# A change to a kernel

A Trainium2 kernel in Tile for eight cores. Each change is traced through the code before it is run; then its result is given, and at the end why.

## The reference

~~~python
import numpy as np
import jax
import jax.numpy as jnp
def _softmax(x, axis=-1):
    return jax.nn.softmax(x, axis=axis)
def _gelu(x):
    return jax.nn.gelu(x, approximate=True)
def _silu(x):
    return jax.nn.silu(x)
def _sigmoid(x):
    return jax.nn.sigmoid(x)
def _layernorm(x, axis=-1, eps=1e-05):
    m = jnp.mean(x, axis=axis, keepdims=True)
    v = jnp.var(x, axis=axis, keepdims=True)
    return (x - m) / jnp.sqrt(v + eps)
def _scatter_add(tgt, idx, src, axis=0):
    return tgt.at[idx].add(src)
def _segment_sum(src, seg, n):
    return jax.ops.segment_sum(src, seg, n)
kernel_name = 'mk_macaron_d1_jaxref_r4_5ff95c'
def setup_float32(seed: int=0):
    np.random.seed(seed)
    _w = jnp.asarray
    def _L0_attn_setup():
        import jax, jax.numpy as jnp
        import numpy as np
        CHUNK = 32
        key = jax.random.key(0)
        ks = jax.random.split(key, 7)
        B, T, D = (4, 2048, 256)
        s = 1.0 / np.sqrt(D)
        return {'x': jax.random.normal(ks[0], (B, T, D), jnp.float32), 'W_q': jax.random.normal(ks[1], (D, D), jnp.float32) * s, 'W_k': jax.random.normal(ks[2], (D, D), jnp.float32) * s, 'W_v': jax.random.normal(ks[3], (D, D), jnp.float32) * s, 'W_g': jax.random.normal(ks[4], (D, D), jnp.float32) * s, 'W_o': jax.random.normal(ks[5], (D, D), jnp.float32) * s, 'log_decay': jax.random.normal(ks[6], (D,), jnp.float32) * 0.1}
    _L0_attn_in = _L0_attn_setup()
    def _L0_ffn_setup():
        import jax, jax.numpy as jnp
        import numpy as np
        B, N, D = (4, 1024, 256)
        E, S, F = (16, 64, 512)
        DO = 256
        EPS = 1e-05
        def _layernorm(x, g, b):
            mu = jnp.mean(x, axis=-1, keepdims=True)
            var = jnp.mean(jnp.square(x - mu), axis=-1, keepdims=True)
            return (x - mu) * jax.lax.rsqrt(var + EPS) * g + b
        key = jax.random.key(0)
        ks = jax.random.split(key, 8)
        d = {'x': jax.random.normal(ks[0], (B, N, D), dtype=jnp.float32), 'norm_g': jnp.ones((D,), jnp.float32), 'norm_b': jnp.zeros((D,), jnp.float32), 'slot_g': jnp.ones((D,), jnp.float32), 'slot_b': jnp.zeros((D,), jnp.float32), 'scale': jnp.ones((1,), jnp.float32), 'slot_embeds': jax.random.normal(ks[1], (E, S, D), jnp.float32) / np.sqrt(D), 'Wg': jax.random.normal(ks[2], (E, D, F), jnp.float32) * np.sqrt(2.0 / (D + F)), 'bg': jnp.zeros((E, F), jnp.float32), 'Wu': jax.random.normal(ks[3], (E, D, F), jnp.float32) * np.sqrt(2.0 / (D + F)), 'bu': jnp.zeros((E, F), jnp.float32), 'Wd': jax.random.normal(ks[4], (E, F, DO), jnp.float32) * np.sqrt(2.0 / (F + DO)), 'bd': jnp.zeros((E, DO), jnp.float32)}
        return d
    _L0_ffn_in = _L0_ffn_setup()
    _d = {'L0_attn_x': _L0_attn_in['x'], 'L0_attn_W_q': _L0_attn_in['W_q'], 'L0_attn_W_k': _L0_attn_in['W_k'], 'L0_attn_W_v': _L0_attn_in['W_v'], 'L0_attn_W_g': _L0_attn_in['W_g'], 'L0_attn_W_o': _L0_attn_in['W_o'], 'L0_attn_log_decay': _L0_attn_in['log_decay'], 'L0_ffn_norm_g': _L0_ffn_in['norm_g'], 'L0_ffn_norm_b': _L0_ffn_in['norm_b'], 'L0_ffn_slot_g': _L0_ffn_in['slot_g'], 'L0_ffn_slot_b': _L0_ffn_in['slot_b'], 'L0_ffn_scale': _L0_ffn_in['scale'], 'L0_ffn_slot_embeds': _L0_ffn_in['slot_embeds'], 'L0_ffn_Wg': _L0_ffn_in['Wg'], 'L0_ffn_bg': _L0_ffn_in['bg'], 'L0_ffn_Wu': _L0_ffn_in['Wu'], 'L0_ffn_bu': _L0_ffn_in['bu'], 'L0_ffn_Wd': _L0_ffn_in['Wd'], 'L0_ffn_bd': _L0_ffn_in['bd']}
    _x0 = _d['L0_attn_x']
    _d['L0_attn_x'] = jax.random.normal(jax.random.fold_in(jax.random.key(0), 1), (4, 2048, 256), dtype=_x0.dtype)
    del _x0
    return _d
def reference_float32(L0_attn_x, L0_attn_W_q, L0_attn_W_k, L0_attn_W_v, L0_attn_W_g, L0_attn_W_o, L0_attn_log_decay, L0_ffn_norm_g, L0_ffn_norm_b, L0_ffn_slot_g, L0_ffn_slot_b, L0_ffn_scale, L0_ffn_slot_embeds, L0_ffn_Wg, L0_ffn_bg, L0_ffn_Wu, L0_ffn_bu, L0_ffn_Wd, L0_ffn_bd):
    def _L0_attn_ref(x, W_q, W_k, W_v, W_g, W_o, log_decay):
        import jax, jax.numpy as jnp
        import numpy as np
        CHUNK = 32
        B, T, D = x.shape
        C = CHUNK
        nc = T // C
        Q = x @ W_q.T
        K = x @ W_k.T
        V = x @ W_v.T
        decay = jax.lax.stop_gradient(jax.nn.sigmoid(log_decay[0]))
        pos = jnp.arange(C, dtype=x.dtype)
        diff = pos[:, None] - pos[None, :]
        mask = jnp.where(diff >= 0, decay ** diff, jnp.zeros((), x.dtype))
        Qc = Q.reshape(B, nc, C, D)
        Kc = K.reshape(B, nc, C, D)
        Vc = V.reshape(B, nc, C, D)
        S = jnp.einsum('bncd,bnkd->bnck', Qc, Kc) * mask
        O = jnp.einsum('bnck,bnkd->bncd', S, Vc).reshape(B, T, D)
        gate = jax.nn.sigmoid(x @ W_g.T)
        out = gate * O @ W_o.T + x
        return out
    def _L0_ffn_ref(x, norm_g, norm_b, slot_g, slot_b, scale, slot_embeds, Wg, bg, Wu, bu, Wd, bd):
        import jax, jax.numpy as jnp
        import numpy as np
        B, N, D = (4, 1024, 256)
        E, S, F = (16, 64, 512)
        DO = 256
        EPS = 1e-05
        def _layernorm(x, g, b):
            mu = jnp.mean(x, axis=-1, keepdims=True)
            var = jnp.mean(jnp.square(x - mu), axis=-1, keepdims=True)
            return (x - mu) * jax.lax.rsqrt(var + EPS) * g + b
        x = _layernorm(x, norm_g, norm_b)
        se = _layernorm(slot_embeds, slot_g, slot_b) * scale
        logits = jnp.einsum('bnd,esd->bnes', x, se)
        dispatch = jax.nn.softmax(logits, axis=1)
        combine = jax.nn.softmax(logits.reshape(x.shape[0], x.shape[1], -1), axis=-1)
        slots = jnp.einsum('bnd,bnes->besd', x, dispatch)
        gate = jax.nn.gelu(jnp.einsum('besd,edf->besf', slots, Wg) + bg[None, :, None, :], approximate=False)
        up = jnp.einsum('besd,edf->besf', slots, Wu) + bu[None, :, None, :]
        eout = jnp.einsum('besf,efo->beso', gate * up, Wd) + bd[None, :, None, :]
        eout = eout.reshape(eout.shape[0], -1, eout.shape[-1])
        return jnp.einsum('bns,bso->bno', combine, eout)
    x = L0_attn_x
    x = x + 0.5 * _L0_ffn_ref(_layernorm(x, axis=-1), L0_ffn_norm_g, L0_ffn_norm_b, L0_ffn_slot_g, L0_ffn_slot_b, L0_ffn_scale, L0_ffn_slot_embeds, L0_ffn_Wg, L0_ffn_bg, L0_ffn_Wu, L0_ffn_bu, L0_ffn_Wd, L0_ffn_bd)
    x = x + _L0_attn_ref(_layernorm(x, axis=-1), L0_attn_W_q, L0_attn_W_k, L0_attn_W_v, L0_attn_W_g, L0_attn_W_o, L0_attn_log_decay)
    x = x + 0.5 * _L0_ffn_ref(_layernorm(x, axis=-1), L0_ffn_norm_g, L0_ffn_norm_b, L0_ffn_slot_g, L0_ffn_slot_b, L0_ffn_scale, L0_ffn_slot_embeds, L0_ffn_Wg, L0_ffn_bg, L0_ffn_Wu, L0_ffn_bu, L0_ffn_Wd, L0_ffn_bd)
    return x
_drawn_inputs = setup_float32
def setup_float32(seed=0):
    import zlib
    import numpy as np
    out = dict(_drawn_inputs(seed))
    spreads = {'L0_ffn_norm_g': (1.0, 0.2),
     'L0_ffn_norm_b': (0.0, 0.1),
     'L0_ffn_slot_g': (1.0, 0.2),
     'L0_ffn_slot_b': (0.0, 0.1),
     'L0_ffn_bg': (0.0, 0.1),
     'L0_ffn_bu': (0.0, 0.1),
     'L0_ffn_bd': (0.0, 0.1)}
    factors = {}
    for name, (base, spread) in spreads.items():
        noise = np.random.default_rng([zlib.crc32(name.encode()), seed]).standard_normal(out[name].shape)
        drawn = base * np.exp(spread * noise) if base else spread * noise
        out[name] = jnp.asarray(drawn.astype(out[name].dtype))
    for name, factor in factors.items():
        out[name] = (out[name] * factor).astype(out[name].dtype)
    return out
def setup_inputs():
    return {k: jnp.asarray(v).astype(jnp.bfloat16) for k, v in setup_float32(0).items()}
def reference(**inputs):
    out = reference_float32(**{k: v.astype(jnp.float32) for k, v in inputs.items()})
    return jax.tree.map(lambda v: v.astype(jnp.bfloat16), out)
~~~

## The kernel

This version passes the check below. Parts that the changes do not touch are left out, as marked.

~~~python
import concourse.bass as bass
import numpy as np
from contextlib import contextmanager
import concourse.tile as tile
from concourse import mybir
from concourse.libnrt import get_dma_mask_from_physical, logical_to_physical_core_id
from concourse.libnrt import PhysicalAddress
ACT = mybir.ActivationFunctionType
OP = mybir.AluOpType
AX = mybir.AxisListType
F32 = mybir.dt.float32
BF = mybir.dt.bfloat16
ENG = mybir.EngineType
D = 256
NT = 8
EPS = 1e-5
HOP = 0.16
LOOK = 0.1
NCH = 8
def input_shard_spec():
    ab = ("core_a", "core_b")
    return {
        "L0_attn_x": (ab, "hbm", None),
        "L0_ffn_Wg": ("hbm", None, None),
        "L0_ffn_Wu": ("hbm", None, None),
        "L0_ffn_Wd": ("hbm", None, None),
        "L0_ffn_bg": ("hbm", None),
        "L0_ffn_bu": ("hbm", None),
        "L0_ffn_bd": ("hbm", None),
    }
def _peer(arm, rank):
    base = arm.logical - arm.logical % 8
    phys = logical_to_physical_core_id(base + rank, arm.node_id_4)
    pa = PhysicalAddress.from_phys(phys)
    mask = get_dma_mask_from_physical(arm.pa.phys, phys)
    return dict(pid=pa.pnc, routing_id=pa.rid, dma_engine_mask=mask)
class _Op:
    __slots__ = ("eng", "fn", "dur", "lat", "deps", "idx", "start", "end", "prio", "succ", "nb")
def _is_ap(v):
    return hasattr(v, "tensor") and hasattr(v, "ap") and hasattr(v, "offset")
# ... lines 41 to 49 left out
    idx = np.zeros(1, dtype=np.int64)
    for st, n in dims[1:]:
        idx = (idx[:, None] + st * np.arange(n)[None, :]).reshape(-1)
    idx = np.unique(idx + off) * sz // 2
    if sz == 4:
        idx = np.concatenate([idx, idx + 1])
    return ap.tensor.name, p0 // 32, (p0 + np_ - 1) // 32, idx
class _Eng:
    def __init__(self, rec, name, real):
        self._r, self._n, self._e = rec, name, real
    def __getattr__(self, m):
        real = getattr(self._e, m)
        def call(*a, **k):
            self._r.record(self._n, m, real, a, k)
        return call
class _Rec:
    def __init__(self, tc):
        nc = tc.nc
        self.tc = tc
        self.ops = []
        self.last = {}
        self._grp = None
        self.V = _Eng(self, "DVE", nc.vector)
        self.S = _Eng(self, "ACT", nc.scalar)
        self.P = _Eng(self, "POOL", nc.gpsimd)
        self.T = _Eng(self, "PE", nc.tensor)
        self.Y = _Eng(self, "SP", nc.sync)
    def _state(self, name):
        if name not in self.last:
            self.last[name] = ({}, {})
        return self.last[name]
# ... lines 81 to 84 left out
        name, q0, q1, idx = b
        wr, rd = self._state(name)
# ... lines 87 to 98 left out
    def op(self, eng, fn, reads=(), writes=(), dur=0.1, lat=0.0, nb=0):
        o = _Op()
        o.eng, o.fn, o.dur, o.lat, o.nb = eng, fn, dur, lat, nb
        o.deps, o.idx, o.succ = set(), len(self.ops), []
        self.ops.append(o)
        for r in reads:
            self._touch(o, r, False)
        for w in writes:
            self._touch(o, w, True)
        o.deps.discard(o.idx)
        return o
# ... lines 110 to 169 left out
    def group(self):
        self._grp = []
        yield
        g, self._grp = self._grp, None
        def go():
            for c in g:
                c[0]()
        self.op("PE", go, [r for c in g for r in c[1]], [w for c in g for w in c[2]],
                sum(c[3] for c in g), g[-1][4])
    @staticmethod
    def _hop(o, q):
        if o.nb:
            return 0.0
        if o.eng == q.eng:
            return 0.0 if o.eng == "PE" else 0.13
        return HOP + o.lat
    def schedule(self):
# ... lines 187 to 198 left out
        free = {}
        left = [len(o.deps) for o in ops]
        avail = {}
        ready = {}
        for o in ops:
            if not left[o.idx]:
                ready.setdefault(o.eng, []).append((0.0, o.idx))
        done = 0
        order = []
        dma = 0.0
        while done < len(ops):
            best = None
            for e, lst in ready.items():
                if not lst:
                    continue
                f = free.get(e, 0.0)
                t = max(f, min(r for r, _ in lst))
                if best is None or t < best[0]:
                    best = (t, e)
            t, e = best
            lst = ready[e]
            cand = [(-ops[i].prio, i, r) for r, i in lst if r <= t + LOOK]
            _, i, r = min(cand)
            t = max(t, r)
            lst.remove((r, i))
# ... lines 224 to 227 left out
            if o.nb:
                dma = max(dma, o.end + 0.7) + o.nb / 345e3
                fin = dma + (0.9 if e in ("SP", "ACT") else 0.1)
            order.append(i)
            done += 1
# ... lines 233 to 238 left out
        self.est = max(o.end for o in ops)
        return order
    def run(self):
        order = self.schedule()
        E = ENG
        with self.tc.manual_schedule(engines={E.PE, E.Activation, E.DVE, E.Pool, E.SP}):
            for i in order:
                self.ops[i].fn()
def kernel(tc, ins, outs):
    with tc.sbuf_pool(name="const", bufs=1) as cp, \
         tc.psum_pool(name="ps", bufs=1) as pp:
        _body(tc, ins, outs, cp, pp)
def _body(tc, ins, outs, cp, pp):
    nc = tc.nc
    ins = {k: v[:] for k, v in ins.items()}
    out = outs[0][:]
    slsend = [cp.tile([128, 4, 130], mybir.dt.int32, name="slsend")] * 2
    slrecv = [cp.tile([128, 4, 130], mybir.dt.int32, name=f"slrecv{k}") for k in range(2)]
    eown = [cp.tile([128, 4, 256], BF, name="eown")] * 2
    erecv = [cp.tile([128, 4, 256], BF, name=f"erecv{k}") for k in range(2)]
    orecv = cp.tile([128, NCH, 7, NT // NCH, 256], BF, name="orecv")
    osend = cp.tile([128, NT, D], BF, name="sb")
    wTh = [cp.tile([128, 516], mybir.dt.int32, name=f"wTh{k}") for k in range(2)]
    with tc.collective(
        replica_groups=[list(range(8))],
        shared_outs=[t[:] for t in slrecv + erecv] + [orecv[:], wTh[0][:]],
        sems=7 + NCH,
    ) as cc:
        R = _Rec(tc)
        _main(tc, nc, R, ins, out, cp, pp, cc, list(cc.sems),
              slsend, slrecv, eown, erecv, orecv, osend, wTh)
        R.run()
def _main(tc, nc, R, ins, out, cp, pp, cc, sems, slsend, slrecv, eown, erecv, orecv, osend, wTh):
    V, S, P, T, Y = R.V, R.S, R.P, R.T, R.Y
    rots = {}
    def rot(name, shape, dt, n):
        if name not in rots:
            rots[name] = [[cp.tile(shape, dt, name=f"{name}{k}") for k in range(n)], 0]
        r = rots[name]
        r[1] += 1
        return r[0][(r[1] - 1) % n]
    def const(name, shape, dt):
        return cp.tile(shape, dt, name=name)
    ps = pp.tile([128, 8, 512], F32, name="ps")
    def bank(b, lo=0, hi=512):
        return ps[:, b, lo:hi]
    def bank2(b):
        return ps[:, b:b + 2, :].rearrange("p b c -> p (b c)")
    def bankh(b, lo=0, hi=1024):
        return ps[:, b, :].bitcast(BF)[:, lo:hi]
    qn = {}
    def quarter(b):
        q = qn.get(b, 0)
        qn[b] = q + 1
        return bankh(b, (q % 4) * 256, (q % 4) * 256 + 256)
    def swap(dst, src, sem):
        box = {}
        def send():
            for arm in tc.SwitchCoreId([ENG.Pool], n=128):
                rank = arm.logical % 8
                to = _peer(arm, rank ^ 1)
                cc.remote_dma(dst, src, remote_sem=sem, **to)
                box["inc"] = bin(to["dma_engine_mask"]).count("1")
        def wait():
            cc.wait_inc(sem, box["inc"], acquire=[dst])
        s = R.op("POOL", send, [src], [], 0.5, 0.0, src.nbytes())
        w = R.op("POOL", wait, [src], [dst], 0.05)
        w.deps.add(s.idx)
        return s
    xb = const("xb", [128, NT, D], BF)
    xv = ins["L0_attn_x"].flatten_outer_dims().rearrange("(i p) d -> p i d", p=128)
    for lo, hi in ((0, 2), (2, 5), (5, 8)):
        Y.dma_start(xb[:, lo:hi, :], xv[:, lo:hi, :])
    rows = const("rows", [128, 4, D], BF)
    scl = const("scl", [128, 1], BF)
    S.dma_start(scl[:], ins["L0_ffn_scale"].unsqueeze(0).broadcast_to([128, 1]))
    for k, nm in ((0, "slot_g"), (2, "norm_g"), (3, "norm_b"), (1, "slot_b")):
        S.dma_start(rows[:, k, :], ins["L0_ffn_" + nm].unsqueeze(0).broadcast_to([128, D]))
    sb = osend
    sev = ins["L0_ffn_slot_embeds"].flatten_outer_dims()
    def load_se():
        pid = nc.sync.partition_id()
        own = nc.sync.snap((pid % 2) * 512)
        nc.sync.dma_start(sb[:, 0:4, :],
                          sev[bass.ds(own, 512), :].rearrange("(i p) d -> p i d", p=128))
    R.op("SP", load_se, [], [sb[:, 0:4]], 1.5, 0.0, 262144)
    ldt = const("ldt", [128, 1], BF)
    Y.dma_start(ldt[:], ins["L0_attn_log_decay"][0:1].unsqueeze(0).broadcast_to([128, 1]))
    gbr = const("gbr", [4, 128], BF)
    for q, nm in enumerate(["norm_g", "norm_b"]):
        Y.dma_start(gbr[2 * q:2 * q + 2, :], ins["L0_ffn_" + nm].rearrange("(k p) -> k p", p=128))
    bdt = const("bdt", [128, 4, D], BF)
    bdv = ins["L0_ffn_bd"].rearrange("(j e) d -> e j d", e=2)
    for e in range(2):
        Y.dma_start(bdt[64 * e:64 * e + 64], bdv[e:e + 1].broadcast_to([64, 4, D]))
    bgu = const("bgu", [128, 2, 4, 128], BF)
    P.memset(bgu[:], 0.0)
    wat = {}
    for nm in ["W_q", "W_k", "W_v", "W_g", "W_o"]:
        wat[nm] = const("n" + nm, [128, 2, D], BF)
        Y.dma_start(wat[nm][:], ins["L0_attn_" + nm].rearrange("(k p) d -> p k d", p=128))
    for q, nm in enumerate(["bg", "bu"]):
        Y.dma_start(bgu[0:8, q], ins["L0_ffn_" + nm].rearrange("(j e) (f p) -> (e f) j p", e=2, p=128))
    wg = const("wg", [128, 8, 2, 512], BF)
    wu = const("wu", [128, 8, 2, 512], BF)
    wd = const("wd", [128, 4, 4, 2, 256], BF)
    ident = const("ident", [128, 128], BF)
    def mk_ident():
        g = nc.gpsimd
        g.memset(ident[:], 1.0)
        g.affine_select(out=ident[:], in_=ident[:], compare_op=OP.is_equal, fill=0.0, base=0,
                        pattern=[[-1, 128]], channel_multiplier=1)
    R.op("POOL", mk_ident, [], [ident[:]], 0.5)
    mhalf = const("mhalf", [128, NT], F32)
    P.memset(mhalf[:], -0.5)
# ... lines 354 to 357 left out
    def mk_sel():
        g = nc.gpsimd
        g.memset(sel[:], 1.0)
        g.affine_select(out=sel[:], in_=sel[:], compare_op=OP.is_ge, fill=0.0, base=0,
                        pattern=[[1, 512]], channel_multiplier=-64)
        g.affine_select(out=sel[:], in_=sel[:], compare_op=OP.is_ge, fill=0.0, base=63,
                        pattern=[[-1, 512]], channel_multiplier=64)
    R.op("POOL", mk_sel, [], [sel[:]], 2.0)
    def stats(srcs, a, b):
        k = len(srcs)
        st = rot("bn", [128, 4, 6], F32, 8)
        mv = rot("mv", [128, 4, 2], F32, 8)
        r = rot("r", [128, 4], F32, 8)
        t = rot("rst", [128, 4], F32, 8)
        for q, s_ in enumerate(srcs):
            V.bn_stats(st[:, q, :], s_)
            V.bn_aggr(mv[:, q, :], st[:, q, :])
        P.tensor_scalar(t[:, 0:k], mv[:, 0:k, 1], a, b, op0=OP.mult, op1=OP.add)
        P.tensor_tensor(r[:, 0:k], t[:, 0:k], mhalf[:, 0:k], op=OP.pow)
        return mv, r
    sclf = const("sclf", [128, 1], F32)
    V.tensor_copy(sclf[:], scl[:])
    GN = const("GN", [128, D], F32)
    GB = const("GB", [128, D], F32)
    BN = const("BN", [128, 258], F32)
    tb = rot("lc", [128, 1024], BF, 2)[:, 0:512].bitcast(F32)
    sg = const("sg", [128, 4], F32)
    Dm = [const(f"Dm{k}", [128, NT, 512], BF) for k in range(2)]
    P.memset(BN[:, 128:129], 0.0)
    V.scalar_tensor_tensor(GN[:], in0=rows[:, 0, :], scalar=sclf[:], in1=rows[:, 2, :],
                           op0=OP.mult, op1=OP.mult)
    V.scalar_tensor_tensor(GB[:], in0=rows[:, 0, :], scalar=sclf[:], in1=rows[:, 3, :],
                           op0=OP.mult, op1=OP.mult)
    V.tensor_reduce(sg[:, 0:1], GB[:], axis=AX.X, op=OP.add)
    V.tensor_scalar(sg[:, 1:2], sg[:, 0:1], -1.0, None, op0=OP.mult)
    V.scalar_tensor_tensor(tb[:, 0:256], in0=rows[:, 1, :], scalar=sclf[:], in1=rows[:, 3, :],
                           op0=OP.mult, op1=OP.mult)
    V.tensor_reduce(sg[:, 2:3], tb[:, 0:256], axis=AX.X, op=OP.add)
    V.scalar_tensor_tensor(tb[:, 0:256], in0=rows[:, 1, :], scalar=sclf[:], in1=rows[:, 2, :],
                           op0=OP.mult, op1=OP.mult)
    V.tensor_scalar(BN[:, 0:128], tb[:, 0:128], tb[:, 255:256], None, op0=OP.subtract)
    V.tensor_scalar(BN[:, 129:257], tb[:, 128:256], tb[:, 255:256], None, op0=OP.subtract)
    wv = [w[:, 0:512].bitcast(BF).rearrange("p (k s) -> p k s", k=2) for w in wTh]
    cv = [w[:, 512:516].bitcast(F32) for w in wTh]
    wD = const("wD", [128, 2, 512], BF)
    jk = const("jk", [128, D], BF)
    def se_group(lo, n, mv, r):
        u = Dm[0][:, lo:lo + n, :].bitcast(F32)
        t = Dm[1][:].rearrange("p a b -> p (a b)")[:, lo * 516:(lo + n) * 516].bitcast(F32) \
            .rearrange("p (a b) -> p a b", b=258)
        sm = rot("sm", [128, 4, 4], F32, 2)
        for q in range(n):
            V.scalar_tensor_tensor(u[:, q, :], in0=sb[:, lo + q, :], scalar=mv[:, q, 0:1], in1=GN[:],
                                   op0=OP.subtract, op1=OP.mult)
        V.scalar_tensor_tensor(sm[:, 1, 0:n], in0=u[:, :, 255], scalar=-1.0, in1=r[:, 0:n],
                               op0=OP.mult, op1=OP.mult)
        for q in range(n):
            S.activation(t[:, q, :].rearrange("p (a b) -> p a b", b=129)[:, :, 0:128],
                         u[:, q, :].rearrange("p (a b) -> p a b", b=128), ACT.Identity,
                         scale=r[:, q:q + 1], bias=sm[:, 1, q:q + 1])
        for q in range(n):
            V.tensor_tensor_reduce(out=jk[:], in0=sb[:, lo + q, :], in1=GB[:], scale=1.0, scalar=0.0,
                                   op0=OP.mult, op1=OP.add, accum_out=sm[:, 0, q:q + 1])
        V.scalar_tensor_tensor(sm[:, 2, 0:n], in0=mv[:, 0:n, 0], scalar=sg[:, 1:2], in1=sm[:, 0, 0:n],
                               op0=OP.mult, op1=OP.add)
        V.tensor_tensor(sm[:, 3, 0:n], sm[:, 2, 0:n], r[:, 0:n], op=OP.mult)
        V.tensor_scalar(cv[1][:, lo:lo + n], sm[:, 3, 0:n], sg[:, 2:3], None, op0=OP.add)
        V.tensor_scalar(t[:, :, 128], sm[:, 3, 0:n], sg[:, 2:3], None, op0=OP.add)
        for q in range(n):
            i = lo + q
            wl = rot("wl", [128, D], BF, 2)
            P.tensor_tensor(wl[:], t[:, q, 0:256], BN[:, 0:256], op=OP.add)
            pt = quarter(7)
            for k in range(2):
                T.transpose(pt[:, k * 128:(k + 1) * 128], wl[:, k * 128:(k + 1) * 128], ident[:])
            S.copy(wv[1][:, :, i * 128:(i + 1) * 128], pt.rearrange("p (k s) -> p k s", k=2))
    x1 = const("x1", [128, NT, D], F32)
    xT = const("xT", [128, NT, 2, 128], BF)
    CT = const("CT", [128, NT, 8, 128], BF)
    negm = const("negm", [128, NT], F32)
    csum = const("csum", [128, NT], F32)
    crec = const("crec", [128, NT], F32)
    run = const("run", [128, 1024], BF)
    def ffn_in(i, src, mv, r, q, pt, lb, ct_copy):
        V.tensor_scalar(
            xh[:, i, :].rearrange("p (a b) -> p a b", b=129)[:, :, 0:128],
            src.rearrange("p (a b) -> p a b", b=128),
            mv[:, q, 0:1], r[:, q:q + 1], op0=OP.subtract, op1=OP.mult)
        for k in range(2):
            T.transpose(pt[:, k * 128:(k + 1) * 128], xh[:, i, k * 128:(k + 1) * 128], ident[:])
        S.copy(xT[:, i].rearrange("p k s -> p (k s)"), pt)
        L = bank2(lb)
        for h in range(2):
            with R.group():
                for k in range(2):
                    T.matmul(L[:, h * 512:(h + 1) * 512], lhsT=xT[:, i, k, :],
                             rhs=wv[h][:, k, :], start=(k == 0), stop=(k == 1))
        lc = run if i == 0 else rot("lc", [128, 1024], BF, 2)
        V.tensor_scalar(lc[:], L, -1.0, None, op0=OP.mult, op1=OP.min,
                        accum_out=negm[:, i:i + 1])
        C = rot("C", [128, 1024], BF, 3)
        S.activation(C[:], L, ACT.Exp, bias=negm[:, i:i + 1], accum_out=csum[:, i:i + 1])
        if i:
            V.tensor_tensor(run[:], run[:], lc[:], op=OP.min)
        dst = CT[:, i].rearrange("p t n -> p (t n)")
        for ct, lo, n, copies in ct_copy:
            for st in range(lo, lo + n):
                T.transpose(ct[:, (st - lo) * 128:(st - lo + 1) * 128],
                            C[:, st * 128:(st + 1) * 128], ident[:])
            for eng, a, b in copies:
                eng(dst[:, a:b], ct[:, a - lo * 128:b - lo * 128])
    dum = const("dum", [128, 2], F32)
    def ffn_mid(f):
        rr = rot("rr", [128, NT], F32, 2)
        rB = rot("rB", [128, NT], BF, 2)
        rS = rot("rS", [128, NT], F32, 2)
        for h in range(2):
            pt = bankh(4, h * 512, h * 512 + 512)
            hs = slice(4 * h, 4 * h + 4)
            for q in range(4):
                st = 4 * h + q
                T.transpose(pt[:, q * 128:(q + 1) * 128], run[:, st * 128:(st + 1) * 128], ident[:])
            V.tensor_reduce(rS[:, hs], pt.rearrange("p (t n) -> p t n", t=4), axis=AX.X, op=OP.min)
            V.tensor_tensor(rB[:, hs], rS[:, hs], cv[h], op=OP.add)
            for q in range(4):
                T.matmul(ps[0:1, 5, q * 128:(q + 1) * 128] if h == 0 else ps[0:1, 6, q * 128:(q + 1) * 128],
                         lhsT=rB[:, 4 * h + q:4 * h + q + 1], rhs=ident[:], start=True, stop=True)
            (V.tensor_copy if h == 0 else S.copy)(wD[0:1, h, :], ps[0:1, 5 + h, :])
        V.tensor_copy(rr[:], rB[:])
        nd = 0
        for h in range(2):
            for g in range(4):
                L = bank2((0, 2, 6)[nd % 3])
                nd += 1
                for q in range(2):
                    i = 2 * g + q
                    with R.group():
                        T.matmul(L[:, q * 512:(q + 1) * 512], lhsT=xT[:, i, 0, :],
                                 rhs=wv[h][:, 0, :], start=True, stop=False)
                        T.matmul(L[:, q * 512:(q + 1) * 512], lhsT=xT[:, i, 1, :],
                                 rhs=wD[:, h, :], start=False, stop=True)
                S.activation(Dm[h][:, 2 * g:2 * g + 2, :].rearrange("p q s -> p (q s)"), L, ACT.Exp)
            if h == 0:
                for j in range(4):
                    acc = bank(4 + j % 2)
                    with R.group():
                        for i in range(NT):
                            T.matmul(acc[:, 0:257], lhsT=Dm[0][:, i, j * 128:(j + 1) * 128],
                                     rhs=xh[:, i, 0:257], start=(i == 0), stop=(i == NT - 1))
                    V.tensor_copy(slsend[f][:, j, 0:128].bitcast(BF).rearrange("p (a b) -> p a b", b=128),
                                  acc[:, 0:258].rearrange("p (a b) -> p a b", b=129)[:, :, 0:128])
                    sc = slsend[f][:, j, 128:130].bitcast(F32)
                    V.tensor_copy(sc[:, 0:1], acc[:, 128:129])
                    V.tensor_copy(sc[:, 1:2], rr[:, j:j + 1])
                swap(slrecv[f][:], slsend[f][:], sems[f])
        rv = slrecv[f][:, :, 128:130].bitcast(F32)
        mn = rot("mn", [128, 4], F32, 2)
        V.tensor_tensor(mn[:], rr[:, 4:8], rv[:, :, 1], op=OP.min)
        ee = rot("ee", [128, 2, 4], F32, 2)
        V.tensor_tensor(ee[:, 0], mn[:], rr[:, 4:8], op=OP.subtract)
        V.tensor_tensor(ee[:, 1], mn[:], rv[:, :, 1], op=OP.subtract)
        S.activation(ee[:], ee[:], ACT.Exp)
        S.activation(dum[:, 0:1], ee[:, 0, 0:1], ACT.Gelu)
        R.ops[-1].dur = 1.4
        t1 = [(rot("C", [128, 1024], BF, 3) if j < 3 else rot("lc", [128, 1024], BF, 2))[:, 0:516].bitcast(F32)
              for j in range(4)]
        sl = [rot("sl", [128, D], BF, 4) for _ in range(4)]
        for j in range(4):
            S.activation(t1[j].rearrange("p (a b) -> p a b", b=129)[:, :, 0:128],
                         slrecv[f][:, j, 0:128].bitcast(BF).rearrange("p (a b) -> p a b", b=128),
                         ACT.Copy, scale=ee[:, 1, j:j + 1])
            V.tensor_tensor(t1[j][:, 128:129], ee[:, 1, j:j + 1], rv[:, j, 0:1], op=OP.mult)
        for j in range(4):
            acc = bank(4 + j)
            with R.group():
                for i in range(NT):
                    T.matmul(acc[:, 0:257], lhsT=Dm[1][:, i, j * 128:(j + 1) * 128],
                             rhs=xh[:, i, 0:257], start=(i == 0), stop=(i == NT - 1))
            v = t1[j]
            V.scalar_tensor_tensor(v[:, 0:257], in0=acc[:, 0:257], scalar=ee[:, 0, j:j + 1],
                                   in1=v[:, 0:257], op0=OP.mult, op1=OP.add)
            den = rot("den", [128, 1], F32, 4)
            V.reciprocal(den[:], v[:, 128:129])
            V.tensor_scalar(sl[j][:].rearrange("p (a b) -> p a b", b=128),
                            v.rearrange("p (a b) -> p a b", b=129)[:, :, 0:128],
                            den[:], None, op0=OP.mult)
        for j in range(4):
            pt = quarter(3)
            for k in range(2):
                T.transpose(pt[:, k * 128:(k + 1) * 128], sl[j][:, k * 128:(k + 1) * 128], ident[:])
            sT = rot("sT", [128, 2, 128], BF, 3)
            V.tensor_scalar(sT[:, 0, :], pt[:, 0:128], gbf[:, 0:1], gbf[:, 2:3],
                            op0=OP.mult, op1=OP.add)
            S.activation(sT[:, 1, :], pt[:, 128:256], ACT.Identity, scale=gbf[:, 1:2], bias=gbf[:, 3:4])
            b0 = 0 if j % 2 == 0 else 4
            for g, w_ in ((0, wg), (1, wu)):
                dst = bank(b0 + g)
                with R.group():
                    T.matmul(dst, lhsT=bgu[:, g, j, :], rhs=sel[:], start=True, stop=False)
                    for e in range(2):
                        for ft in range(4):
                            c0 = e * 256 + ft * 64
                            for k in range(2):
                                T.matmul(dst[:, c0:c0 + 64],
                                         lhsT=w_[:, 2 * j + e, k, ft * 128:(ft + 1) * 128],
                                         rhs=sT[:, k, e * 64:(e + 1) * 64],
                                         start=False, stop=(e == 1 and ft == 3 and k == 1))
            gl = rot("gl", [128, 512], BF, 2)
            S.activation(gl[:], bank(b0), ACT.Gelu)
            hh = rot("hh", [128, 4, 2, 64], BF, 2)
            V.tensor_tensor(hh[:].rearrange("p f e s -> p e f s"),
                            bank(b0 + 1).rearrange("p (e f s) -> p e f s", e=2, f=4),
                            gl[:].rearrange("p (e f s) -> p e f s", e=2, f=4), op=OP.mult)
            db = (2, 6, 2, 7)[j]
            with R.group():
                for ft in range(4):
                    for e in range(2):
                        T.matmul(ps[64 * e:64 * e + 64, db, 0:256], lhsT=hh[:, ft, e, :],
                                 rhs=wd[:, j, ft, e, :], start=(ft == 0), stop=(ft == 3),
                                 tile_position=(0, 64 * e))
            V.tensor_tensor(eown[f][:, j, :], bank(db, 0, 256), bdt[:, j, :], op=OP.add)
            if j == 2:
                swap(erecv[f][:, 0:3], eown[f][:, 0:3], sems[2 + f])
            if j == 3:
                swap(erecv[f][:, 3:4], eown[f][:, 3:4], sems[4 + f])
        S.activation(dum[:, 1:2], gl[:, 0:1], ACT.Tanh)
        R.ops[-1].dur = 1.4
        V.reciprocal(crec[:], csum[:])
        V.tensor_scalar(crec[:], crec[:], 0.5, None, op0=OP.mult)
    def combine(f, i, b, split):
        acc = bank(b, 0, 256)
        def part(sts):
            with R.group():
                for st in sts:
                    src = eown[f] if st >= 4 else erecv[f]
                    T.matmul(acc, lhsT=CT[:, i, st, :], rhs=src[:, st % 4, :],
                             start=(st == 4), stop=(st == 3))
        if split:
            part((4, 5, 6))
            part((7,))
            part((0, 1, 2))
            part((3,))
        else:
            part((4, 5, 6, 7, 0, 1, 2, 3))
        return acc
    for g in range(2):
        mv, r = stats([sb[:, 2 * g + q, :] for q in range(2)], 1.0, EPS)
        se_group(2 * g, 2, mv, r)
    xch = swap(wTh[0][:], wTh[1][:], sems[6])
    P.memset(wg[:, 0, 0, 0:1], 0.0)
    R.ops[-1].deps.add(xch.idx)
    wgv = ins["L0_ffn_Wg"].rearrange("e (k p) f -> p e k f", p=128)
    wuv = ins["L0_ffn_Wu"].rearrange("e (k p) f -> p e k f", p=128)
    first_w = len(R.ops)
    for e in range(8):
        Y.dma_start(wg[:, e], wgv[:, e])
        Y.dma_start(wu[:, e], wuv[:, e])
        Y.dma_start(wd[:, e // 2, :, e % 2, :],
                    ins["L0_ffn_Wd"][e].rearrange("(f p) o -> p f o", p=128))
    for n_, o in enumerate(R.ops[first_w:]):
        if n_:
            o.deps.add(first_w + n_ - 1)
    xs = []
    for g in range(4):
        xs.append(stats([xb[:, 2 * g + q, :] for q in range(2)], 1.0 + EPS, EPS * EPS))
    for h in range(2):
        P.tensor_copy(wD[:, h, :], wv[h][:, 1, :])
    for i in range(NT):
        mv, r = xs[i // 2]
        ffn_in(i, xb[:, i, :], mv, r, i % 2, quarter(4), 2 * (i % 2),
               [(bankh(5 + i % 2), 0, 8, [(S.copy, 0, 768), (V.tensor_copy, 768, 1024)])])
    gbf = const("gbf", [128, 4], F32)
    pt = quarter(7)
    T.transpose(pt[:, 0:4], gbr[:], ident[0:4, 0:4])
    V.tensor_copy(gbf[:], pt[:, 0:4])
    Am = const("Am", [128, 2, D], BF)
    for it in range(2):
        pa = bank(7, it * 256, it * 256 + 256)
        with R.group():
            for o in range(2):
                T.matmul(pa, lhsT=wat["W_q"][:, o, it * 128:(it + 1) * 128],
                         rhs=wat["W_k"][:, o, :], start=(o == 0), stop=(o == 1))
        S.copy(Am[:, it, :], pa)
    wTt = {}
    for n_, nm in enumerate(["W_v", "W_g", "W_o"]):
        wTt[nm] = const("t" + nm, [128, 2, D], BF)
        pt = bankh(7, (n_ % 2) * 512, (n_ % 2) * 512 + 512)
        for it in range(2):
            for o in range(2):
                T.transpose(pt[:, it * 256 + o * 128:it * 256 + (o + 1) * 128],
                            wat[nm][:, o, it * 128:(it + 1) * 128], ident[:])
        S.copy(wTt[nm][:].rearrange("p k d -> p (k d)"), pt)
    mask = const("mask", [128, 4, 32], F32)
    dif = const("dif", [128, 32], F32)
# ... lines 652 to 655 left out
    def mk_dif():
        for b in range(4):
            nc.gpsimd.iota(dif[32 * b:32 * b + 32, :], pattern=[[1, 32]], base=0,
                           channel_multiplier=-1, allow_small_or_imprecise_dtypes=True)
    R.op("POOL", mk_dif, [], [dif[:]], 0.6)
    S.activation(dec[:], ldt[:], ACT.Tanh, scale=0.5)
    V.tensor_scalar(dec[:], dec[:], 0.5, 0.5, op0=OP.mult, op1=OP.add)
    V.tensor_scalar(dps[:], dif[:], 0.0, None, op0=OP.max)
    V.tensor_scalar(dif[:], dif[:], 0.0, 0.5, op0=OP.is_ge, op1=OP.mult)
    P.tensor_tensor(pw[:], dec[:].broadcast_to([128, 32]), dps[:], op=OP.pow)
    R.ops[-1].deps.update(o.idx for o in R.ops[xch.idx:-1] if o.eng == "PE")
    P.tensor_tensor(pw[:], pw[:], dif[:], op=OP.mult)
    for b in range(4):
        P.tensor_copy(mask[32 * b:32 * b + 32, b, :], pw[32 * b:32 * b + 32, :])
    ffn_mid(0)
    def first(i, b, split):
        acc = combine(0, i, b, split)
        V.scalar_tensor_tensor(x1[:, i, :], in0=acc, scalar=crec[:, i:i + 1],
                               in1=xb[:, i, :], op0=OP.mult, op1=OP.add)
    def attn_tile(i):
        if i >= 5:
            first(i, 4, False)
        mv, r = stats([x1[:, i, :]], 1.0, EPS)
        y = rot("y", [128, D], BF, 3)
        V.tensor_scalar(y[:], x1[:, i, :], mv[:, 0, 0:1], r[:, 0:1],
                        op0=OP.subtract, op1=OP.mult)
        P.tensor_tensor(x1[:, i, :], x1[:, i, :], y[:], op=OP.add)
        pt = bankh(6, 512, 768)
        for k in range(2):
            T.transpose(pt[:, k * 128:(k + 1) * 128], y[:, k * 128:(k + 1) * 128], ident[:])
        yT = rot("yT", [128, 2, 128], BF, 3)
        S.copy(yT[:].rearrange("p k s -> p (k s)"), pt)
# ... lines 688 to 732 left out
    TPC = NT // NCH
    ov = out.flatten_outer_dims().rearrange("(r i p) d -> p r i d", r=8, i=NT, p=128)
    def gather(c):
        lo, hi = c * TPC, (c + 1) * TPC
        pl, ph = lo - LAG * TPC, hi - LAG * TPC
        def go():
            for arm in tc.SwitchCoreId([ENG.Pool, ENG.SP], n=128):
                rank = arm.logical % 8
                if rank == 0:
# ... lines 742 to 747 left out
                    if pl >= 0:
                        cc.wait_inc(sems[7 + c - LAG], tot, acquire=[orecv[:, c - LAG]])
                        for i in range(pl, ph):
                            nc.sync.dma_start(ov[:, 1:8, i], orecv[:, c - LAG, :, i - pl])
# ... lines 752 to 756 left out
    LAG = 2
# ... lines 758 to 766 left out
~~~

## The check

Each version is built for the chip and then run in the instruction-level simulator with its race detector on. The run must end, and the outputs must be finite and agree with the reference within bounds. A version can fail by a data race, a semaphore race, a deadlock, NaN or inf, wrong values, a read of memory that it has not written, or a refusal by the build. The simulator fills memory that was never written with NaN and refuses most reads of bytes that still belong to an earlier tile. Tile gives a tile its slot at its first write; tiles of one tag take their slots in the order in which the code first writes them, while other ready work may be reordered; a deadlock over slots is found when the kernel is built.

## Change 1, to the kernel above

~~~diff
--- before.py
+++ after.py
@@ -258,17 +258,17 @@
     erecv = [cp.tile([128, 4, 256], BF, name=f"erecv{k}") for k in range(2)]
     orecv = cp.tile([128, NCH, 7, NT // NCH, 256], BF, name="orecv")
     osend = cp.tile([128, NT, D], BF, name="sb")
-    wTh = [cp.tile([128, 516], mybir.dt.int32, name=f"wTh{k}") for k in range(2)]
+    wTa = cp.tile([128, 8, 258], BF, name="wTa")
     with tc.collective(
         replica_groups=[list(range(8))],
-        shared_outs=[t[:] for t in slrecv + erecv] + [orecv[:], wTh[0][:]],
+        shared_outs=[t[:] for t in slrecv + erecv] + [orecv[:], wTa[:]],
         sems=7 + NCH,
     ) as cc:
         R = _Rec(tc)
         _main(tc, nc, R, ins, out, cp, pp, cc, list(cc.sems),
-              slsend, slrecv, eown, erecv, orecv, osend, wTh)
+              slsend, slrecv, eown, erecv, orecv, osend, wTa)
         R.run()
-def _main(tc, nc, R, ins, out, cp, pp, cc, sems, slsend, slrecv, eown, erecv, orecv, osend, wTh):
+def _main(tc, nc, R, ins, out, cp, pp, cc, sems, slsend, slrecv, eown, erecv, orecv, osend, wTa):
     V, S, P, T, Y = R.V, R.S, R.P, R.T, R.Y
     rots = {}
     def rot(name, shape, dt, n):
@@ -318,10 +318,9 @@
     sev = ins["L0_ffn_slot_embeds"].flatten_outer_dims()
     def load_se():
         pid = nc.sync.partition_id()
-        own = nc.sync.snap((pid % 2) * 512)
-        nc.sync.dma_start(sb[:, 0:4, :],
-                          sev[bass.ds(own, 512), :].rearrange("(i p) d -> p i d", p=128))
-    R.op("SP", load_se, [], [sb[:, 0:4]], 1.5, 0.0, 262144)
+        own = nc.sync.snap(pid * 128)
+        nc.sync.dma_start(sb[:, 0, :], sev[bass.ds(own, 128), :])
+    R.op("SP", load_se, [], [sb[:, 0]], 1.5, 0.0, 65536)
     ldt = const("ldt", [128, 1], BF)
     Y.dma_start(ldt[:], ins["L0_attn_log_decay"][0:1].unsqueeze(0).broadcast_to([128, 1]))
     gbr = const("gbr", [4, 128], BF)
@@ -397,40 +396,59 @@
                            op0=OP.mult, op1=OP.mult)
     V.tensor_scalar(BN[:, 0:128], tb[:, 0:128], tb[:, 255:256], None, op0=OP.subtract)
     V.tensor_scalar(BN[:, 129:257], tb[:, 128:256], tb[:, 255:256], None, op0=OP.subtract)
-    wv = [w[:, 0:512].bitcast(BF).rearrange("p (k s) -> p k s", k=2) for w in wTh]
-    cv = [w[:, 512:516].bitcast(F32) for w in wTh]
     wD = const("wD", [128, 2, 512], BF)
+    wm = const("wm", [128, 258], BF)
     jk = const("jk", [128, D], BF)
-    def se_group(lo, n, mv, r):
-        u = Dm[0][:, lo:lo + n, :].bitcast(F32)
-        t = Dm[1][:].rearrange("p a b -> p (a b)")[:, lo * 516:(lo + n) * 516].bitcast(F32) \
-            .rearrange("p (a b) -> p a b", b=258)
-        sm = rot("sm", [128, 4, 4], F32, 2)
-        for q in range(n):
-            V.scalar_tensor_tensor(u[:, q, :], in0=sb[:, lo + q, :], scalar=mv[:, q, 0:1], in1=GN[:],
-                                   op0=OP.subtract, op1=OP.mult)
-        V.scalar_tensor_tensor(sm[:, 1, 0:n], in0=u[:, :, 255], scalar=-1.0, in1=r[:, 0:n],
+    def wr(h, k):
+        return wTa[:, 4 * h:4 * h + 4, k * 128:(k + 1) * 128]
+    def cv(h):
+        return wTa[:, 4 * h:4 * h + 4, 256:258].bitcast(F32)[:, :, 0]
+    def se_tile(mv, r):
+        se = sb[:, 0, :]
+        u = Dm[0][:, 0, :].bitcast(F32)
+        t = Dm[1][:].rearrange("p a b -> p (a b)")[:, 0:516].bitcast(F32)
+        sm = const("sm", [128, 4], F32)
+        V.scalar_tensor_tensor(u, in0=se, scalar=mv[:, 0, 0:1], in1=GN[:],
+                               op0=OP.subtract, op1=OP.mult)
+        V.scalar_tensor_tensor(sm[:, 1:2], in0=u[:, 255:256], scalar=-1.0, in1=r[:, 0:1],
                                op0=OP.mult, op1=OP.mult)
-        for q in range(n):
-            S.activation(t[:, q, :].rearrange("p (a b) -> p a b", b=129)[:, :, 0:128],
-                         u[:, q, :].rearrange("p (a b) -> p a b", b=128), ACT.Identity,
-                         scale=r[:, q:q + 1], bias=sm[:, 1, q:q + 1])
-        for q in range(n):
-            V.tensor_tensor_reduce(out=jk[:], in0=sb[:, lo + q, :], in1=GB[:], scale=1.0, scalar=0.0,
-                                   op0=OP.mult, op1=OP.add, accum_out=sm[:, 0, q:q + 1])
-        V.scalar_tensor_tensor(sm[:, 2, 0:n], in0=mv[:, 0:n, 0], scalar=sg[:, 1:2], in1=sm[:, 0, 0:n],
+        V.tensor_tensor_reduce(out=jk[:], in0=se, in1=GB[:], scale=1.0, scalar=0.0,
+                               op0=OP.mult, op1=OP.add, accum_out=sm[:, 0:1])
+        V.scalar_tensor_tensor(sm[:, 2:3], in0=mv[:, 0, 0:1], scalar=sg[:, 1:2], in1=sm[:, 0:1],
                                op0=OP.mult, op1=OP.add)
-        V.tensor_tensor(sm[:, 3, 0:n], sm[:, 2, 0:n], r[:, 0:n], op=OP.mult)
-        V.tensor_scalar(cv[1][:, lo:lo + n], sm[:, 3, 0:n], sg[:, 2:3], None, op0=OP.add)
-        V.tensor_scalar(t[:, :, 128], sm[:, 3, 0:n], sg[:, 2:3], None, op0=OP.add)
-        for q in range(n):
-            i = lo + q
-            wl = rot("wl", [128, D], BF, 2)
-            P.tensor_tensor(wl[:], t[:, q, 0:256], BN[:, 0:256], op=OP.add)
-            pt = quarter(7)
-            for k in range(2):
-                T.transpose(pt[:, k * 128:(k + 1) * 128], wl[:, k * 128:(k + 1) * 128], ident[:])
-            S.copy(wv[1][:, :, i * 128:(i + 1) * 128], pt.rearrange("p (k s) -> p k s", k=2))
+        V.tensor_scalar(t[:, 128:129], sm[:, 2:3], r[:, 0:1], sg[:, 2:3], op0=OP.mult, op1=OP.add)
+        V.tensor_copy(wm[:, 256:258].bitcast(F32), t[:, 128:129])
+        S.activation(t.rearrange("p (a b) -> p a b", b=129)[:, :, 0:128],
+                     u.rearrange("p (a b) -> p a b", b=128), ACT.Identity,
+                     scale=r[:, 0:1], bias=sm[:, 1:2])
+        wl = const("wl", [128, D], BF)
+        V.tensor_tensor(wl[:], t[:, 0:256], BN[:, 0:256], op=OP.add)
+        pt = quarter(7)
+        for k in range(2):
+            T.transpose(pt[:, k * 128:(k + 1) * 128], wl[:, k * 128:(k + 1) * 128], ident[:])
+        S.copy(wm[:, 0:256], pt)
+    def spread():
+        def place(t, rank):
+            return (4 if rank % 2 == t // 4 else 0) + t % 4
+        box = set()
+        def send():
+            for arm in tc.SwitchCoreId([ENG.Pool], n=128):
+                rank = arm.logical % 8
+                tot = 0
+                for x in (1, 2, 3, 4, 5, 6, 7):
+                    to = _peer(arm, rank ^ x)
+                    cc.remote_dma(wTa[:, place(rank, rank ^ x)], wm[:], remote_sem=sems[6], **to)
+                    src = logical_to_physical_core_id(arm.logical - rank + (rank ^ x), arm.node_id_4)
+                    tot += bin(get_dma_mask_from_physical(src, arm.pa.phys)).count("1")
+                box.add(tot)
+                nc.gpsimd.tensor_copy(wTa[:, place(rank, rank)], wm[:])
+            assert len(box) == 1, box
+        def wait():
+            cc.wait_inc(sems[6], min(box), acquire=[wTa[:]])
+        s_ = R.op("POOL", send, [wm[:]], [], 2.5, 0.0, 66048 * 7)
+        w = R.op("POOL", wait, [wm[:]], [wTa[:]], 0.5)
+        w.deps.add(s_.idx)
+        return s_
     x1 = const("x1", [128, NT, D], F32)
     xT = const("xT", [128, NT, 2, 128], BF)
     CT = const("CT", [128, NT, 8, 128], BF)
@@ -450,8 +468,8 @@
         for h in range(2):
             with R.group():
                 for k in range(2):
-                    T.matmul(L[:, h * 512:(h + 1) * 512], lhsT=xT[:, i, k, :],
-                             rhs=wv[h][:, k, :], start=(k == 0), stop=(k == 1))
+                    T.matmul(L[:, h * 512:(h + 1) * 512].rearrange("p (a b) -> p a b", b=128),
+                             lhsT=xT[:, i, k, :], rhs=wr(h, k), start=(k == 0), stop=(k == 1))
         lc = run if i == 0 else rot("lc", [128, 1024], BF, 2)
         V.tensor_scalar(lc[:], L, -1.0, None, op0=OP.mult, op1=OP.min,
                         accum_out=negm[:, i:i + 1])
@@ -478,7 +496,7 @@
                 st = 4 * h + q
                 T.transpose(pt[:, q * 128:(q + 1) * 128], run[:, st * 128:(st + 1) * 128], ident[:])
             V.tensor_reduce(rS[:, hs], pt.rearrange("p (t n) -> p t n", t=4), axis=AX.X, op=OP.min)
-            V.tensor_tensor(rB[:, hs], rS[:, hs], cv[h], op=OP.add)
+            V.tensor_tensor(rB[:, hs], rS[:, hs], cv(h), op=OP.add)
             for q in range(4):
                 T.matmul(ps[0:1, 5, q * 128:(q + 1) * 128] if h == 0 else ps[0:1, 6, q * 128:(q + 1) * 128],
                          lhsT=rB[:, 4 * h + q:4 * h + q + 1], rhs=ident[:], start=True, stop=True)
@@ -492,8 +510,8 @@
                 for q in range(2):
                     i = 2 * g + q
                     with R.group():
-                        T.matmul(L[:, q * 512:(q + 1) * 512], lhsT=xT[:, i, 0, :],
-                                 rhs=wv[h][:, 0, :], start=True, stop=False)
+                        T.matmul(L[:, q * 512:(q + 1) * 512].rearrange("p (a b) -> p a b", b=128),
+                                 lhsT=xT[:, i, 0, :], rhs=wr(h, 0), start=True, stop=False)
                         T.matmul(L[:, q * 512:(q + 1) * 512], lhsT=xT[:, i, 1, :],
                                  rhs=wD[:, h, :], start=False, stop=True)
                 S.activation(Dm[h][:, 2 * g:2 * g + 2, :].rearrange("p q s -> p (q s)"), L, ACT.Exp)
@@ -600,10 +618,8 @@
         else:
             part((4, 5, 6, 7, 0, 1, 2, 3))
         return acc
-    for g in range(2):
-        mv, r = stats([sb[:, 2 * g + q, :] for q in range(2)], 1.0, EPS)
-        se_group(2 * g, 2, mv, r)
-    xch = swap(wTh[0][:], wTh[1][:], sems[6])
+    se_tile(*stats([sb[:, 0, :]], 1.0, EPS))
+    xch = spread()
     P.memset(wg[:, 0, 0, 0:1], 0.0)
     R.ops[-1].deps.add(xch.idx)
     wgv = ins["L0_ffn_Wg"].rearrange("e (k p) f -> p e k f", p=128)
@@ -621,7 +637,7 @@
     for g in range(4):
         xs.append(stats([xb[:, 2 * g + q, :] for q in range(2)], 1.0 + EPS, EPS * EPS))
     for h in range(2):
-        P.tensor_copy(wD[:, h, :], wv[h][:, 1, :])
+        P.tensor_copy(wD[:, h, :].rearrange("p (a b) -> p a b", b=128), wr(h, 1))
     for i in range(NT):
         mv, r = xs[i // 2]
         ffn_in(i, xb[:, i, :], mv, r, i % 2, quarter(4), 2 * (i % 2),
~~~

### Trace

1. The hunks in order.
- `_body`: the pair `wTh` (each [128, 516] int32) becomes one tile `wTa` [128, 8, 258] BF, listed in `shared_outs`. The count `sems=7 + NCH` stays.
- `load_se`: each core loads 128 rows at `pid * 128` into `sb[:, 0]`, where it loaded 512 rows before.
- `se_group` becomes `se_tile`, with new tiles `wm` [128, 258], `sm` [128, 4], `wl` [128, 256] and one `quarter(7)`. The helpers `wr` and `cv` index `wTa`.
- `spread` sends `wm` to seven peers on `sems[6]`, copies it locally, and waits.
- `ffn_in` and `ffn_mid` read `wr(h, k)` and `cv(h)`, with PSUM outputs viewed as 4 x 128.
- The call site becomes one `stats`, one `se_tile`, and `xch = spread()`. The `wD` copy reads `wr(h, 1)`.

2. Load. `slot_embeds` is 16 x 64 = 1024 rows. Rank 0 reads 0..127, rank 3 reads 384..511, rank 7 reads 896..1023. The last row is in range for pid 0..7. The recorded size 65536 equals 128*256*2. `stats([sb[:, 0, :]], ...)` and `se_tile` read only `sb[:, 0]`. Does any printed line still read `sb[:, 1:4]` as embeddings? The loop `for g in range(2)` that did is gone. One dependence remains: `pid` must equal the group rank. `pid % 2` was the only use before, while `rank = arm.logical % 8` names the peers. With eight cores in one replica group these are the same numbers, unless the id numbering is unusual. No printed line contradicts it.

3. Arithmetic of `se_tile`. `u` is 512 BF = 256 F32, and `t` is 516 BF = 258 F32. `t[:, 128:129]` gets `sm[:, 2] * r + sg[:, 2]`, the old product followed by the old sum. The two pointer scalars `r` and `sg` are both F32, as the Trainium skill's VectorE page requires of two scalars in one instruction. The activation writes columns 0..127 and 129..256 of `t`. The add reads `t[:, 0:256]`, all written, and `BN[:, 0:256]`. `BN` has 0..127 and 129..256 from the two subtracts and 128 from the memset. The constant goes into `wm[:, 256:258]` as F32 at byte offset 512, aligned. `S.copy` fills `wm[:, 0:256]`. All 258 columns are therefore written before `send`, which records `[wm[:]]` as a read. There is no NaN source here. Moving the `wl` add from Pool to Vector is legal, as all its operands are in SBUF.

4. Placement. Is each tile placed where the old halves stood? Before, half 1 was the core's own half (`pid % 2`), half 0 the partner's. `place(t, rank)` gives 4 + t%4 when `rank % 2 == t // 4`. Receiver 0: tiles 0..3 go to 4..7, and tiles 4..7 to 0..3. Receiver 1: tiles 4..7 go to 4..7, and 0..3 to 0..3. Receiver 6 acts as 0. The call `place(rank, rank ^ x)` passes the sender's tile first and the receiver second, matching the definition. The local copy uses `place(rank, rank)`: rank 0 → 4, rank 3 → 0%2 test: 3%2 = 1 against 3//4 = 0, so slot 3. Rank 5: 1 == 1, slot 5. Rank 7: 1 == 1, slot 7. For receiver 3 the senders are 0,1,2,4,5,6,7, giving slots 0,1,2,4,5,6,7, and slot 3 is local. Eight distinct slots, none left unwritten. `combine` uses `eown` for st >= 4, so the own-half convention still holds.

5. Semaphore. Each sender raises `sems[6]` on the receiver by the popcount of its mask. The receiver sums `get_dma_mask_from_physical(src, arm.pa.phys)` over the seven sources, with arguments in sender, receiver order as in `_peer`. Could a partial sum satisfy the wait? The wait asks for the sum of all seven, so only all seven reach it. Nothing else printed uses `sems[6]`: slots use `sems[f]` (0,1), experts 2..5, and the gather `sems[7 + c]`. Could the totals differ between ranks? `assert len(box) == 1` would then stop the build. The seven peers `rank ^ x` are the rest of the same aligned group of eight, that is one chip, for every rank. The sum is equal if the masks' sizes follow a pattern symmetric over those eight. The helper's table is not printed, so a small risk remains here.

6. Local copy against the wait. `send` runs `nc.gpsimd.tensor_copy(wTa[:, place(rank, rank)], wm[:])` but records no write. Does PE see those bytes? The recorder only picks an order: `w.deps.add(s_.idx)` puts `wait` after `send`, and `wait` records `[wTa[:]]` as written, so every reader comes later in the order. The actual synchronization is by Tile, which follows real accesses: the copy writes a slice of `wTa`, and `acquire=[wTa[:]]` covers that slice, so a write-after-write edge leads into the acquire and on to the readers. Peers' writes never touch the local slot (step 4), so the copy and the incoming DMAs are disjoint. No earlier local access to `wTa` exists, so an early arrival overwrites nothing.

7. Is `wm` overwritten while being sent? It is written once, by `se_tile`, called once. The seven DMAs and the local copy only read it. No issue of a reused send buffer arises.

8. Deadlock. Every core's Pool issues its send before its wait, and this send needs no peer's data. `P.memset(wg[...])` depends on `xch.idx`, the send, as before. The weight DMA chain follows it. No cycle.

9. Operands. `wr(h, k)` is [128, 4, 128] with row step 258: 512 moving elements, output 4 x 128 contiguous in one bank. Partition p of `wm[:, k*128 + s]` is column k*128+p of `wl` for slot s, the column that `xT` takes from `xh`, so contraction over p is right. In `ffn_mid` the second matmul uses flat `wD[:, h, :]` on the same 512 columns, in the same column order. `cv(h)` has byte offset 512 + 516*slot, a multiple of 4; as F32 the step is 129 elements. It has [128, 4] shape like `rS[:, hs]`. The footprint routine is partly left out; its printed lines scale steps by `sz // 2`, which fits.

10. PSUM. `quarter(7)` is now called once before the `gbr` transpose, so that transpose takes quarter 1 instead of 0. It overlaps `pa` at `it = 0` (bytes 0..1023). The V copy to `gbf` is a recorded read of it before the write, and the access goes through the recorder. No accumulation group is open in bank 7 at that moment, as each group that can stand near it in that bank is issued whole.

11. Space: old 4128 + 1024 (`wl`) + 128 (`sm`); new 4128 + 516 + 512 + 16. It shrinks. The names `wm`, `sm`, `wl` do not clash with the printed numbered ones. Lines 688 to 732 are left out, but no printed line keeps `wv` or `wTh`.

12. Weighing. Values, slots, counts and aliases all close. The riskiest new access is the unrecorded local write of `wTa` inside `send`, closed by `w.deps.add(s_.idx)` with `acquire=[wTa[:]]`. Remaining doubts are the `len(box) == 1` assertion and the id numbering, neither shown to fail. The forecast is a pass.

Verdict before the run: it passes the check (chance of passing: 80 in 100).

### Result

The version produced NaN or inf.

~~~text
concourse.bass_interp.WorkerFailure: Worker process crashed during simulation: 3 (exit code 1)
Worker 3 raised bass_rust.NonfiniteError: wm_142 has 2 nan elements, 0.006056201550387597%
~~~

## Trying a fix

Worker 3's simulation stopped on a non-finite value in `wm_142`: 2 NaN elements, and 2 of 128 * 258 = 33024 is the printed 0.006056...%. So `wm` was judged as BF. The change declares it BF but stores an F32 in columns 256:258. The low 16 bits of a finite F32 are arbitrary; read as bf16 they are NaN whenever bits 7 to 14 are all ones and the lower seven are not all zero. About 1 partition in 256 does that by chance. `send` reads `wm[:]` as BF in `remote_dma` and in the Pool copy; the message names neither. The old `wTh` was int32. A repair needs int32 carriers at both ends, as with `slsend`, and typed views. The local copy is split into BF and F32 parts, since an int32 copy may pass through fp32.

~~~diff
--- before.py
+++ after.py
@@ -259,5 +259,5 @@
     orecv = cp.tile([128, NCH, 7, NT // NCH, 256], BF, name="orecv")
     osend = cp.tile([128, NT, D], BF, name="sb")
-    wTa = cp.tile([128, 8, 258], BF, name="wTa")
+    wTa = cp.tile([128, 8, 129], mybir.dt.int32, name="wTa")
     with tc.collective(
         replica_groups=[list(range(8))],
@@ -398,10 +398,10 @@
     V.tensor_scalar(BN[:, 129:257], tb[:, 128:256], tb[:, 255:256], None, op0=OP.subtract)
     wD = const("wD", [128, 2, 512], BF)
-    wm = const("wm", [128, 258], BF)
+    wm = const("wm", [128, 129], mybir.dt.int32)
     jk = const("jk", [128, D], BF)
     def wr(h, k):
-        return wTa[:, 4 * h:4 * h + 4, k * 128:(k + 1) * 128]
+        return wTa[:].bitcast(BF)[:, 4 * h:4 * h + 4, k * 128:(k + 1) * 128]
     def cv(h):
-        return wTa[:, 4 * h:4 * h + 4, 256:258].bitcast(F32)[:, :, 0]
+        return wTa[:, 4 * h:4 * h + 4, 128:129].bitcast(F32)[:, :, 0]
     def se_tile(mv, r):
         se = sb[:, 0, :]
@@ -418,5 +418,5 @@
                                op0=OP.mult, op1=OP.add)
         V.tensor_scalar(t[:, 128:129], sm[:, 2:3], r[:, 0:1], sg[:, 2:3], op0=OP.mult, op1=OP.add)
-        V.tensor_copy(wm[:, 256:258].bitcast(F32), t[:, 128:129])
+        V.tensor_copy(wm[:, 128:129].bitcast(F32), t[:, 128:129])
         S.activation(t.rearrange("p (a b) -> p a b", b=129)[:, :, 0:128],
                      u.rearrange("p (a b) -> p a b", b=128), ACT.Identity,
@@ -427,5 +427,5 @@
         for k in range(2):
             T.transpose(pt[:, k * 128:(k + 1) * 128], wl[:, k * 128:(k + 1) * 128], ident[:])
-        S.copy(wm[:, 0:256], pt)
+        S.copy(wm[:, 0:128].bitcast(BF), pt)
     def spread():
         def place(t, rank):
@@ -442,5 +442,7 @@
                     tot += bin(get_dma_mask_from_physical(src, arm.pa.phys)).count("1")
                 box.add(tot)
-                nc.gpsimd.tensor_copy(wTa[:, place(rank, rank)], wm[:])
+                own = place(rank, rank)
+                nc.gpsimd.tensor_copy(wTa[:, own, 0:128].bitcast(BF), wm[:, 0:128].bitcast(BF))
+                nc.gpsimd.tensor_copy(wTa[:, own, 128:129].bitcast(F32), wm[:, 128:129].bitcast(F32))
             assert len(box) == 1, box
         def wait():
~~~

The packed constant now travels as int32 and is computed on only as F32, so no half of it is judged as bf16. Both rows stay 516 bytes, so space, slots, the 66048 sent bytes and the counts are unchanged. New risks are the BF view of the whole three-dimensional int32 tile and its footprint in the partly hidden recorder. A later fault in the seven-way exchange, hidden so far, also remains possible. Neither has a printed sign against it, so a pass is likelier. Chance of passing: 83 in 100.

The patched version passed the check.

The run confirms that the int32 carriers and typed views together pass; it tests no hunk alone, and the patched version was not run on a chip. The DMAs move the same bytes, so for them the patch only quiets the check; the local copy now reads the constant as F32. Whether that split was needed is not proven. No overlap or part of the seven-way exchange is given up, and no other printed place shows the slip.

## Why change 1 failed

A float tile's elements are tested under the dtype of the view that reads them, here `wm[:]` as BF, whatever was packed into them; that the test is made on a read is inferred from the message and the repair. `wTh` protected these lines before: it was int32 and was computed on only through `.bitcast(BF)` and `.bitcast(F32)` views, as `slsend` and `slrecv` still are.

On a chip the bits are a valid fp32 low half moved as bytes by DMA; how a Pool bf16 copy treats such a pattern is not run, and nothing printed shows harm, so only the checker objects.

The trace in hindsight. Step 3 went wrong: "All 258 columns are therefore written before `send` ... There is no NaN source here." It assumed that NaN can come only from unwritten bytes, and checked alignment of `wm[:, 256:258]` but not what its two halves mean under the tile's own dtype. The diff showed it: `mybir.dt.int32` on the removed `wTh` became BF. Step 1 recorded the dtype change without any later step following it. Step 6 looked at the very copy that reads all of `wm[:]` as BF and asked only about ordering. Its conclusion about the order stands. Step 8 treats the wait as something Pool issues; `cc.wait_inc` executes nothing by default and holds no engine, and the users of `wTa` wait. The no-deadlock finding survives. The sums in steps 4, 10 and 11 hold on recount. Step 12's named risk, the unrecorded local write, was not the fault: the patched version passed with that write still unrecorded.

To carry over. When a float tile carries bits packed under another dtype, as the BF `wm` carried an fp32 here, check every read or send that covers them: they can be tested as values of the float dtype and count as NaN though all bytes are written.
